# A change to a kernel

A Trainium2 kernel in raw Bass. Each change is traced through the code before it is run; then its result is given, and at the end why.

## The inputs

From the reference program:

~~~python
kernel_name = 'mk_recurrent_d1_jaxref_r8_89405d'
_drawn_inputs = setup_inputs
def setup_inputs(seed: int=0):
    np.random.seed(seed)
    _w = jnp.asarray
    def _L0_attn_setup():
        import jax, jax.numpy as jnp
        import numpy as np
        D = 128
        H = 16
        DH = D // H
        key = jax.random.key(seed)
        ks = jax.random.split(key, 7)
        s = 0.02
        return {'z': jax.random.normal(ks[0], (8, 128, D), dtype=jnp.float32), 'ln_w': jnp.ones((D,), dtype=jnp.float32), 'ln_b': jnp.zeros((D,), dtype=jnp.float32), 'W_qkv': jax.random.normal(ks[1], (D, 3 * D), dtype=jnp.float32) * s, 'b_qkv': jnp.zeros((3 * D,), dtype=jnp.float32), 'W_proj': jax.random.normal(ks[2], (D, D), dtype=jnp.float32) * s, 'b_proj': jnp.zeros((D,), dtype=jnp.float32)}
    _L0_attn_in = _L0_attn_setup()
    def _L0_ffn_setup():
        import jax, jax.numpy as jnp
        import numpy as np
        from jax import lax
        D = 128
        H = 512
        E = 8
        TOPK = 2
        key = jax.random.key(seed)
        ks = jax.random.split(key, 7)
        s = 0.02
        return {'x': jax.random.normal(ks[0], (2, 256, D), dtype=jnp.float32), 'W1': jax.random.normal(ks[1], (E, D, H), dtype=jnp.float32) * s, 'b1': jnp.zeros((E, H), dtype=jnp.float32), 'W2': jax.random.normal(ks[2], (E, H, D), dtype=jnp.float32) * s, 'b2': jnp.zeros((E, D), dtype=jnp.float32), 'Wr': jax.random.normal(ks[3], (D, E), dtype=jnp.float32) * s, 'br': jnp.zeros((E,), dtype=jnp.float32)}
    _L0_ffn_in = _L0_ffn_setup()
    _d = {'L0_attn_z': _L0_attn_in['z'], 'L0_attn_ln_w': _L0_attn_in['ln_w'], 'L0_attn_ln_b': _L0_attn_in['ln_b'], 'L0_attn_W_qkv': _L0_attn_in['W_qkv'], 'L0_attn_b_qkv': _L0_attn_in['b_qkv'], 'L0_attn_W_proj': _L0_attn_in['W_proj'], 'L0_attn_b_proj': _L0_attn_in['b_proj'], 'L0_ffn_W1': _L0_ffn_in['W1'], 'L0_ffn_b1': _L0_ffn_in['b1'], 'L0_ffn_W2': _L0_ffn_in['W2'], 'L0_ffn_b2': _L0_ffn_in['b2'], 'L0_ffn_Wr': _L0_ffn_in['Wr'], 'L0_ffn_br': _L0_ffn_in['br']}
    _x0 = _d['L0_attn_z']
    _d['L0_attn_z'] = jax.random.normal(jax.random.fold_in(jax.random.key(seed), 1), (4, 1024, 128), dtype=_x0.dtype)
    del _x0
    return _d
def setup_inputs(seed=0):
    import zlib
    import numpy as np
    out = dict(_drawn_inputs(seed))
    spreads = {'L0_attn_ln_w': (1.0, 0.6),
     'L0_attn_ln_b': (0.0, 0.8),
     'L0_attn_b_qkv': (0.0, 0.8),
     'L0_attn_b_proj': (0.0, 0.8),
     'L0_ffn_b1': (0.0, 0.8),
     'L0_ffn_b2': (0.0, 0.1),
     'L0_ffn_br': (0.0, 0.1)}
    factors = {'L0_attn_W_qkv': 8.0, 'L0_attn_W_proj': 8.0, 'L0_ffn_W1': 2.961, 'L0_ffn_W2': 2.671}
    for name, (base, spread) in spreads.items():
        noise = np.random.default_rng([zlib.crc32(name.encode()), seed]).standard_normal(out[name].shape)
        drawn = base * np.exp(spread * noise) if base else spread * noise
        out[name] = jnp.asarray(drawn.astype(out[name].dtype))
    for name, factor in factors.items():
        out[name] = (out[name] * factor).astype(out[name].dtype)
    return out
~~~

## The kernel

This version passes the check below. Parts that the changes do not touch are left out, as marked.

~~~python
from contextlib import ExitStack
import concourse.bass as bass
from concourse import mybir
ALU = mybir.AluOpType
ACT = mybir.ActivationFunctionType
AX = mybir.AxisListType
F32 = mybir.dt.float32
F32R = mybir.dt.float32r
BF16 = mybir.dt.bfloat16
I32 = mybir.dt.int32
P = 128
TG = 512
TT = TG // P
PARTS = 3
SLOTS = 6
Q_PARTS = (0, 1, 2, 0, 1, 0)
K_PARTS = (0, 1, 0, 1, 0, 2)
HALF = 64
VC = 32
# ... lines 20 to 22 left out
class Chain:
    def __init__(self, eng, sem):
        self.eng, self.sem, self.n = eng, sem, 0
# ... lines 26 to 28 left out
    def sync(self):
        self.eng.wait_ge(self.sem, self.n)
    def end(self):
        self.sync()
        self.eng.sem_inc(self.sem, -self.n)
# ... lines 34 to 39 left out
def attention_and_experts(nc, x, ln_w, ln_b, w_qkv, b_qkv, w_proj, b_proj, w1, b1, w2, b2, w_r, b_r, out):
    B, N, D = x.shape
    E, _, HID = w1.shape
    H = 16
    DH = D // H
    SCALE = float(DH) ** -0.5
    NG = B * N // TG
    HC = HID // P
    HT = E * HC
    KT = N // P
    NT = N // P
    RAW = 8
    LAG = 8
    PAIRS = B * H // 2
    PB = H // 2
    QROWS = DH * SLOTS
    SROWS = QROWS + PARTS
    VR = DH + 1
    PR = 4
    MXR = 3
    SC = HID // P - 1
    HS = E * SC
    HR = 4
    FR = 3
    WBR = 4
    NM = 2 * PARTS * NT
    assert D == P and N % TG == 0 and N // TG == 2 and HID % P == 0 and SROWS <= HALF
    x_g = x.rearrange("b (g t p) d -> (b g) p t d", p=P, t=TT)
    out_g = out.rearrange("b (g t p) d -> (b g) p t d", p=P, t=TT)
    q_dram = nc.dram_tensor("q_rows_dram", (B, D, SLOTS, N), BF16, kind="Internal").ap()
    k_dram = nc.dram_tensor("k_rows_dram", (B, D, SLOTS, N), BF16, kind="Internal").ap()
    w_dram = nc.dram_tensor("expert_w_dram", (NG, TT, E, P), F32, kind="Internal").ap()
    m_dram = nc.dram_tensor("neg_max_dram", (PAIRS, NM, P), BF16, kind="Internal").ap()
    with ExitStack() as ctx:
# ... lines 74 to 77 left out
        xh = sb("xn_t_hi", [P, NG, TG], F32R)
        xl = sb("xn_t_lo", [P, NG, TG], F32R)
        ffn = sb("ffn_t", [P, NG, TG])
# ... lines 81 to 83 left out
        q_m = sb("q_max_stack", [P, 2, N], BF16)
        k_m = sb("k_max_stack", [P, 2, N], BF16)
# ... lines 86 to 88 left out
        mx = sb("neg_max_half", [P, MXR, 2, 2 * NT])
        nm = sb("neg_max_rest", [P, 2, 2, NT])
        nmp = sb("neg_max_parts", [P, 2, 2, PARTS, NT], BF16)
# ... lines 92 to 99 left out
        wbc = fs("expert_w_bc", [P, WBR, TG])
        hh = fs("h_hi", [P, HR, TG], F32R)
        hl = fs("h_lo", [P, HR, TG], F32R)
        h32 = fs("h_split", [P, FR, TG])
        hf = fs("h_full", [P, 2, TG])
        prod = fs("prod", [P, 2, TG])
        acc = fs("acc", [P, TG])
        xz = fs("xz", [P, TT, D])
        xnT = fs("xn_t", [P, TG])
        znT = fs("zn_t", [P, TG])
        qkf = fs("qk_full", [P, 2, TG])
        qkp = fs("qk_parts", [P, 2, PARTS, TG], BF16)
        wqkv_sb = fs("wqkv_sb", [P, 3 * D])
        wr_sb = fs("wr_sb", [P, E])
        bv_bc = fs("bv_bc", [P, D])
        br_bc = fs("br_bc", [P, E])
        st1 = fs("bn_parts", [P, TT, 6])
        mv = fs("mean_var", [P, TT, 2])
        nwt = fs("newton", [P, 5, TT])
        guess = fs("guess", [P, TT], I32)
        lg = fs("logits", [P, TT, E])
        top = fs("top8", [P, TT, 8])
        rt = fs("router", [P, 6, TT, E])
        rs = fs("router_sum", [P, 2, TT])
        wT = fs("w_t", [TT * E, P])
        rows = acc[0:48, 0:P]
        ffn_ctx.close()
        w_raw = ffn
        att_ctx = ExitStack()
        ats = lambda name, shape, dt=F32: sb(name, shape, dt, att_ctx)
        p_sb = ats("p_ring", [P, PR, 2, 2, TG])
        wp_sb = ats("wp_sb", [P, D])
        o_sb = ats("o_sb", [P, 2, TG])
        rden = ats("rden", [P, 2, 2, 2, TT])
        msa = ats("msa", [P, B * NT, D])
        msaT = ats("msa_t", [P, 2, TG])
        y = ats("y", [P, NG, TG])
        x_out = ats("x_out", [P, NG, TT, D])
        att_ctx.close()
        psum = ctx.enter_context(nc.psum_tensor("psum", [P, 8 * TG], F32))
        bank = [psum[:, i * TG:(i + 1) * TG] for i in range(8)]
        b5, b6, b7 = bank[5], bank[4], bank[7]
        scores_bank = [psum[:, 2 * i * TG:(2 * i + 2) * TG] for i in range(2)]
        o_bank = bank[4]
        ring = [bank[5], bank[6], bank[7]]
        early_bank = psum[:, 6 * TG:8 * TG].rearrange("p (b k) -> p b k", b=2)
        MAXES = [(p, t, c) for p in range(PAIRS) for t in range(NT) for c in range(2)]
        EARLY = 8 * 2 * NT
        EARLY_PAIRS = EARLY // (2 * NT)
        BLOCKS = PAIRS * KT
        O_TURN = 5
# ... lines 151 to 160 stand in the diff
            ring_at[item] = len(RING)
# ... lines 162 to 177 stand in the diff
        EARLY_DONE = [EARLY_AT[(p + 1) * 2 * NT - 1] for p in range(EARLY_PAIRS)]
        EARLY_TURN = [2 * HT + 2, 2 * HT + 28, 3 * HT + 26, 4 * HT + 26, 5 * HT + 26, 6 * HT + 26, 7 * HT + 5, 8 * HT + 1]
        EARLY_MIN = [d + 2 for d in EARLY_DONE]
        def ring_bank(item):
            return ring[ring_at[item] % len(ring)]
        def ring_free(eng, item):
            at = ring_at[item] - len(ring)
            if at < 0:
# ... lines 186 to 192 stand in the diff
                eng.wait_ge(S("od"), k + 1)
        def maxes_of(p):
            m = (p + 1) * 2 * NT
            return m if m <= EARLY else EARLY + 2 * (m - EARLY)
        C_B1, C_B2 = 0, HT
        C_LNW, C_LNB, C_BQ, C_BK, C_BP = (HT + E + i for i in range(5))
        NROW = HT + E + 5
        BESIDE = NG - NG // B
        POOL_GATES = range(2 * BESIDE // 3)
        DVE_GATES = [g for g in range(NG) if g not in POOL_GATES]
        def col(i):
            return cols[:, i:i + 1]
        sems = {}
        def S(name):
            if name not in sems:
                sems[name] = sem("s_" + name)
            return sems[name]
        s_wbc = [sem(f"s_wbc{e}") for e in range(E)]
        def wait(eng, name, it, per, k):
            if isinstance(it, int):
                if it * per + k > 0:
                    eng.wait_ge(S(name), it * per + k)
            else:
                eng.wait_ge(S(name), it * per + k)
        def weights_lo(eng, n):
            e, slot = n // 2, n % RAW
            hi, lo = ((w1h, w1l), (w2h, w2l))[n % 2]
            eng.wait_ge(S("w_hi"), n + 1)
            w = HID if n % 2 == 0 else SC * D
            eng.tensor_tensor(lo[:, e, :], w_raw[:, slot, 0:w], hi[:, e, :].bitcast(F32), ALU.subtract)\
                .then_inc(S("w_lo_v" if n < RAW else "w_lo_p"), 1)
        def G(t, g):
            return t[:, g, :] if isinstance(g, int) else t[:, bass.ds(g, 1), :].rearrange("p a t -> p (a t)")
        def split(i):
            return i % HC < SC
        def nth(i):
            return (i // HC) * SC + min(i % HC, SC)
        def by_vector(i):
            return i % HC == 0
        def hl_done(eng, g, i):
# ... lines 233 to 236 left out
            if by_vector(i):
                eng.wait_ge(S("hl_v"), g * E + i // HC + 1)
            else:
                eng.wait_ge(S("hl_p"), (g * E + i // HC) * (SC - 1) + i % HC)
        def gelu_done(eng, g, i):
# ... lines 242 to 245 left out
            if split(i):
                eng.wait_ge(S("h32"), g * HS + nth(i) + 1)
            else:
                eng.wait_ge(S("hf"), g * E + i // HC + 1)
# ... lines 250 to 254 left out
        def prepare_first(pre, experts, extra=None, ahead=AHEAD):
            run_slots(range(HT), (pre(0), 0), (extra or {}, 0),
                      ({at: experts(0).get(k, []) for at, k in ahead.items()}, 0))
        def expert_phase(experts, pre, first=None, extra=None):
            full = range(HT)
            extra = extra or {}
            for g in range(NG):
                now = {k: steps for k, steps in experts(g).items() if g or k not in AHEAD.values()}
                plans = [(first or {}, 0)] if g == 0 else [(experts(g - 1), HT)]
                plans.append((extra, g * HT))
                if g + 1 < NG:
                    plans.append((pre(g + 1), 0))
                plans.append((now, 0))
# ... lines 268 to 270 left out
        def sp_weight(sp, n):
            e, slot = n // 2, n % RAW
            if n >= RAW:
                sp.wait_ge(S("w_lo_v"), n - RAW + 1)
            dst = w_raw[:, slot, :]
            if n % 2 == 0:
                sp.dma_start(dst, w1[e, :, :]).then_inc(S(f"w_raw{slot}"), 16)
            else:
                sp.dma_start(dst[:, 0:SC * D].rearrange("p (c d) -> p c d", c=SC),
                             w2[e, 0:SC * P, :].rearrange("(c p) d -> p c d", p=P)).then_inc(S(f"w_raw{slot}"), 16)
# ... lines 281 to 287 left out
            sp.dma_start(dst.rearrange("t e p -> (t e) p"), wT[:, :]).then_inc(S("w_st"), 16)
        def sp_store_qk(sp, g):
            b, half = g // 2, g % 2
            tokens = slice(half * TG, (half + 1) * TG) if isinstance(g, int) else bass.ds(half * TG, TG)
            def batch(t):
                return t[b] if isinstance(g, int) else t[bass.ds(b, 1)].rearrange("a r i t -> (a r) i t")
            wait(sp, "qp", g, 2, 1)
            dst = batch(q_dram)[:, :, tokens]
            sp.dma_start(dst[:, 0:3, :], qkp[:, 0, :, :]).then_inc(S("qp_st"), 16)
            sp.dma_start(dst[:, 3:5, :], qkp[:, 0, 0:2, :]).then_inc(S("qp_st"), 16)
            sp.dma_start(dst[:, 5:6, :], qkp[:, 0, 0:1, :]).then_inc(S("qp_st"), 16)
            wait(sp, "qp", g, 2, 2)
            dst = batch(k_dram)[:, :, tokens]
            sp.dma_start(dst[:, 0:2, :], qkp[:, 1, 0:2, :]).then_inc(S("qp_st"), 16)
            sp.dma_start(dst[:, 2:4, :], qkp[:, 1, 0:2, :]).then_inc(S("qp_st"), 16)
            sp.dma_start(dst[:, 4:6, :], qkp[:, 1, 0:3:2, :]).then_inc(S("qp_st"), 16)
        def sp_wbc(sp, g, e):
            if e == 0:
                wait(sp, "w_st", g, 16, 16)
            wait(sp, "stt", g, E, e + 1 - WBR)
            src = w_dram[g, :, e, :] if isinstance(g, int) else \
                w_dram[bass.ds(g, 1), :, e, :].rearrange("a t p -> (a t) p")
            sp.dma_start(wbc[:, e % WBR, :].rearrange("p (t c) -> p t c", t=TT), src.partition_broadcast(P))\
                .then_inc(s_wbc[e], 16)
        def sp_rows(sp, p, q_to, k_to, name):
            b, slot = p // PB, p % 2
            for hh in range(2):
                h = 2 * (p % PB) + hh
                for t, to in ((q_dram, q_to), (k_dram, k_to)):
                    rows_of = t[b].rearrange("(h d) s t -> h (d s) t", d=DH)[h]
                    sp.dma_start(to[HALF * hh:HALF * hh + QROWS, slot, :], rows_of).then_inc(S(f"{name}{slot}"), 16)
        def sp_store_max(sp, p):
            sp.wait_ge(S("mTc"), p + 1)
            sp.dma_start(m_dram[p], nmT[:, p % 2, :]).then_inc(S(f"m_st{p % 2}"), 16)
        def sp_load_max(sp, p):
            slot = p % 2
            sp.wait_ge(S(f"m_st{slot}"), 16 * (p // 2 + 1))
            for hh in range(2):
                sp.dma_start(q_s[HALF * hh + QROWS:HALF * hh + SROWS, slot, :],
                             m_dram[p].rearrange("(h i t) c -> h i (t c)", h=2, i=PARTS)[hh])\
# ... lines 328 to 334 stand in the diff
                sp.wait_ge(S("S"), 2 * KT * (p - 1))
            sp_rows(sp, p, q_s, k_s, "st")
        @block.sync
        def _(sp):
            sp_load_x(sp, 0)
            for r0, r1, src in ((0, HT, b1.rearrange("e (c p) -> (e c) p", p=P)), (HT, HT + E, b2),
                                (C_LNW, C_LNW + 1, ln_w.rearrange("(a p) -> a p", a=1)),
                                (C_LNB, C_LNB + 1, ln_b.rearrange("(a p) -> a p", a=1)),
                                (C_BQ, C_BQ + 2, b_qkv[0:2 * D].rearrange("(a p) -> a p", p=P)),
                                (C_BP, C_BP + 1, b_proj.rearrange("(a p) -> a p", a=1))):
                sp.dma_start(rows[r0:r1, :], src).then_inc(S("rows"), 16)
            sp.dma_start(wqkv_sb[:, :], w_qkv).then_inc(S("const"), 16)
            sp.dma_start(wr_sb[:, :], w_r).then_inc(S("const"), 16)
            sp.dma_start(bv_bc[:, :], b_qkv[2 * D:3 * D].partition_broadcast(P)).then_inc(S("const"), 16)
            sp.dma_start(br_bc[:, :], b_r.partition_broadcast(P)).then_inc(S("const"), 16)
            for n in range(RAW):
                sp_weight(sp, n)
            sp_load_x(sp, 1)
            def spread_w(g, es=range(E)):
                for e in es:
                    sp_wbc(sp, g, e)
            sp.dma_start(w2f[:, :, :], w2.rearrange("e (c p) d -> p e c d", p=P)[:, :, SC, :]).then_inc(S("w2f"), 16)
            for n in range(RAW, RAW + 3):
                sp_weight(sp, n)
            sp_store_w(sp, 0)
            spread_w(0, range(WBR))
            for n in range(RAW + 3, 2 * E):
                sp_weight(sp, n)
            sp_store_qk(sp, 0)
            spread_w(0, range(WBR, E))
            for g in range(1, NG):
                sp_store_w(sp, g)
                sp_store_qk(sp, g)
                if g == 1:
                    sp.wait_ge(S("ones"), 1)
                    sp.wait_ge(S("qp_st"), 2 * QP_ST)
                    for p in range(2):
                        sp_max_rows(sp, p)
                if g in (2, 3):
# ... lines 374 to 386 left out
            sp_max_rows(sp, EARLY_PAIRS + 1)
# ... lines 388 to 392 left out
            for n in range(BLOCKS):
# ... lines 394 to 398 left out
                for q in range(EARLY_PAIRS, PAIRS):
# ... lines 400 to 409 left out
            for slot in range(2):
                sp.wait_ge(S(f"m_st{slot}"), PAIRS // 2 * 16)
        @block.gpsimd
        def _(pool):
            for n, t in enumerate((ident, ident_b)):
# ... lines 415 to 434 left out
            def neg_parts(p):
                slot = p % 2
# ... lines 437 to 439 left out
                r = nm[:, slot, :, :]
                part = [nmp[:, slot, :, i, :] for i in range(PARTS)]
# ... lines 442 to 467 left out
            def experts(g):
# ... lines 469 to 475 left out
                def low_h(i):
                    def step():
# ... lines 478 to 481 left out
                        pool.tensor_tensor(hl[:, (g * HS + j) % HR, :], h32[:, (g * HS + j) % FR, :],
                                           hh[:, (g * HS + j) % HR, :].bitcast(F32), ALU.subtract)\
# ... lines 484 to 486 left out
                for i in range(HT):
                    if split(i) and not by_vector(i):
                        plan.setdefault(i, []).append(low_h(i))
# ... lines 490 to 494 left out
            expert_phase(experts, pre,
                         first={2 * (n - RAW) + 4: [lambda n=n: weights_lo(pool, n)] for n in range(RAW, 2 * E)},
                         extra={EARLY_MIN[p] + 1: [lambda p=p: neg_parts(p)] for p in range(EARLY_PAIRS)})
            pool.wait_ge(S("m2"), NG * HT)
            pool.wait_ge(S("acc"), NG * (E - 1))
            for p in range(EARLY_PAIRS, PAIRS):
                g = p - EARLY_PAIRS
# ... lines 502 to 505 left out
            for k, g in enumerate(POOL_GATES):
# ... lines 507 to 510 left out
        def _(act):
            act.wait_ge(S("cols_t"), 1)
            act.activation(cols[:, 0:NROW], b7[:, 0:NROW], ACT.Copy).then_inc(S("cols"), 1)
            def weights_hi(n):
                e, slot = n // 2, n % RAW
                hi = (w1h, w2h)[n % 2]
                act.wait_ge(S(f"w_raw{slot}"), 16 * (n // RAW + 1))
                w = HID if n % 2 == 0 else SC * D
                act.activation(hi[:, e, :], w_raw[:, slot, 0:w], ACT.Copy).then_inc(S("w_hi"), 1)
# ... lines 520 to 554 left out
            def experts(g):
                def gelu(i):
                    def step():
# ... lines 558 to 567 left out
                        act.activation(hh[:, (g * HS + j) % HR, :], up, ACT.Gelu, bias=col(C_B1 + i))\
                            .then_inc(S("hh"), 1)
# ... lines 570 to 574 left out
            def neg_max_t(p, early=False):
                m_tr = (b5 if early else ring_bank(("mT", p)))[0:NM, 0:P // 2].bitcast(BF16)
# ... lines 577 to 583 left out
            expert_phase(experts, pre, first={2 * (n - RAW) + 2: hi([n]) for n in range(RAW, 2 * E)},
                         extra={EARLY_TURN[p] + 1: [lambda p=p: neg_max_t(p, early=True)] for p in range(EARLY_PAIRS)})
# ... lines 586 to 590 left out
            for n in range(BLOCKS):
# ... lines 592 to 607 left out
        def _(pe):
            pe.wait_ge(S("ident"), 2)
            pe.wait_ge(S("rows"), 6 * 16)
            pe.transpose(b7[:, 0:NROW], rows[0:NROW, :], ident[0:NROW, 0:NROW]).then_inc(S("cols_t"), 1)
# ... lines 612 to 651 left out
                    m.then_inc(S("v"), 1)
                return {9: [t1], 12: [logits], 15: [t2], 18: [qk], 21: [w_t], 25: [v]}
            def experts(g):
                def up(i):
                    def step():
                        if i == 0:
                            wait(pe, "xl", g, 1, 1)
                        if isinstance(g, int) and g == 0 and i % HC == 0:
                            n = 2 * (i // HC) + 2
                            pe.wait_ge(S("w_lo_v" if n <= RAW else "w_lo_p"), n if n <= RAW else n - RAW)
                        gelu_done(pe, g, i - 2)
                        e, c = i // HC, i % HC
                        o = bank[i % 2][:, :]
                        ws = slice(c * P, (c + 1) * P)
                        pe.matmul(o, w1h[:, e, ws], G(xh, g), start=True, stop=False)
                        pe.matmul(o, w1l[:, e, ws], G(xh, g), start=False, stop=False)
                        pe.matmul(o, w1h[:, e, ws], G(xl, g), start=False, stop=True).then_inc(S("h"), 1)
                    return step
                def down(i):
                    def step():
                        e, c = i // HC, i % HC
                        if c == 0:
                            wait(pe, "stt", g, E, e - 1)
                        o = bank[2 + e % 2][:, :]
                        ws = slice(c * D, (c + 1) * D)
                        if not split(i):
                            wait(pe, "hf", g, E, e + 1)
                            if isinstance(g, int) and g == 0 and e == 0:
                                pe.wait_ge(S("w2f"), 16)
                            pe.matmul(o, w2f[:, e, :], hf[:, e % 2, :], start=False, stop=True).then_inc(S("m2"), 1)
                            return
                        j = nth(i)
                        at = (g * HS + j) % HR
                        wait(pe, "hh", g, HS, j + 1)
                        pe.matmul(o, w2h[:, e, ws], hh[:, at, :], start=(c == 0), stop=False)
                        pe.matmul(o, w2l[:, e, ws], hh[:, at, :], start=False, stop=False)
                        hl_done(pe, g, i)
                        pe.matmul(o, w2h[:, e, ws], hl[:, at, :], start=False, stop=False).then_inc(S("m2"), 1)
                    return step
                plan = {i: [up(i)] for i in range(HT)}
# ... lines 692 to 719 stand in the diff
                    pe.wait_ge(S("wT"), min(NG, (EARLY_TURN[p] - 22) // HT + 2))
                else:
                    ring_free(pe, ("mT", p))
                m_tr = (b5 if early else ring_bank(("mT", p)))[0:NM, 0:P // 2].bitcast(BF16)
                pe.transpose(m_tr, nmp[:, p % 2, :, :, :].rearrange("p h i t -> p (h i t)"), ident_b[:, :])\
# ... lines 725 to 736 stand in the diff
                if s > 1:
                    pe.wait_ge(S("P"), s - 1)
# ... lines 739 to 749 stand in the diff
                pe.wait_ge(S("P"), 2 * n + 2)
                if kt == 0:
                    if p > 0:
                        pe.wait_ge(S("oe"), p)
                    else:
                        pe.wait_ge(S("o_zero"), 1)
                for hh in range(2):
                    for a in range(2):
                        at = VC * (2 * hh + a)
                        i = pe.matmul(o_bank[at:at + VR, :], v_sb[:, b * KT + kt, 2 * (p % PB) + hh, :],
                                      p_sb[:, n % PR, a, hh, :], start=(kt == 0), stop=(kt == KT - 1),
                                      skip_group_check=True)
                i.then_inc(S("PV"), 1)
            def o_t(p):
                pe.wait_ge(S("oe"), p + 1)
                to = o_bank
                if p + 1 < PAIRS:
                    ring_free(pe, ("oT", p))
                    to = ring_bank(("oT", p))
                for j in range(TT):
                    i = pe.transpose(to[:, j * P:(j + 1) * P], o_sb[:, p % 2, j * P:(j + 1) * P], ident[:, :])
# ... lines 771 to 777 stand in the diff
                wait(pe, "tmc", 0, 0, g - 1)
                for t in range(TT):
                    m = pe.transpose(bank[5 + g % 2][:, t * P:(t + 1) * P], msa[:, g * TT + t, :], ident[:, :])
                m.then_inc(S("tm"), 1)
            def project(g):
                if g == 0:
                    pe.wait_ge(S("wp"), 16)
                wait(pe, "tmc", 0, 0, g + 1)
                wait(pe, "y", 0, 0, g)
                pe.matmul(bank[7][:, :], wp_sb[:, :], msaT[:, g % 2, :], start=True, stop=True)\
                    .then_inc(S("tp"), 1)
            def y_turn(g):
                if g in POOL_GATES:
                    wait(pe, "yg_p", 0, 0, POOL_GATES.index(g) + 1)
                else:
                    wait(pe, "yg_v", 0, 0, DVE_GATES.index(g) + 1)
                wait(pe, "ty", 0, 0, g + 1 - len(ring))
                if g == 2:
                    pe.wait_ge(S("y"), NG)
                for t in range(TT):
                    m = pe.transpose(ring[g % len(ring)][:, t * P:(t + 1) * P], y[:, g, t * P:(t + 1) * P],
                                     ident[:, :])
                m.then_inc(S("tt"), 1)
            ends = {}
            for g in range(BESIDE):
                ends.setdefault(2 * g, []).append(lambda g=g: msa_turn(g))
                ends.setdefault(2 * g + 2, []).append(lambda g=g: project(g))
            pe.wait_ge(S("h32"), NG * HS)
# ... lines 806 to 827 stand in the diff
            pv(BLOCKS - 1)
            for at in range(2 * (BLOCKS - TAIL), 2 * BESIDE + 2):
                for step in ends.get(at, []):
                    step()
            o_t(PAIRS - 1)
            for step in (msa_turn, project, y_turn):
                for g in range(0 if step is y_turn else BESIDE, NG):
                    step(g)
        @block.vector
        def _(dve):
            ch = Chain(dve, S("dve_own"))
            def guess_rsqrt(g, k):
                def step():
                    v, y, hv = (nwt[:, i, :] for i in (0, 1 if k == 1 else 4, 2))
                    if k == 1:
                        ch.mark(dve.tensor_scalar(v, mv[:, :, 1], EPS, None, ALU.add))
                    else:
                        r = nwt[:, 1, :]
                        ch.mark(dve.tensor_tensor(v, mv[:, :, 1], r, ALU.mult))
                        ch.sync()
                        ch.mark(dve.tensor_tensor(v, v, r, ALU.mult))
                        ch.sync()
                        ch.mark(dve.tensor_scalar(v, v, EPS, None, ALU.add))
                    ch.sync()
                    ch.mark(dve.tensor_scalar(guess[:, :], v.bitcast(I32), 1, None, ALU.logical_shift_right))
                    ch.mark(dve.tensor_scalar(hv, v, -0.5, None, ALU.mult))
                    ch.sync()
                    dve.tensor_scalar(y.bitcast(I32), guess[:, :], -1.0, float(RSQRT_GUESS), ALU.mult, ALU.add)\
                        .then_inc(S("guess"), 1)
                    if isinstance(g, int) and g == 0:
                        newton(k)
                return step
            def newton(k):
                y, hv, a = (nwt[:, i, :] for i in (1 if k == 1 else 4, 2, 3))
                dve.wait_ge(S("guess"), k)
                for n in range(NEWTON):
                    ch.mark(dve.tensor_tensor(a, y, y, ALU.mult))
                    ch.sync()
                    ch.mark(dve.tensor_tensor(a, a, hv, ALU.mult))
                    ch.sync()
# ... lines 868 to 884 left out
            def pre(g):
# ... lines 886 to 921 left out
                def router_sum():
# ... lines 923 to 925 left out
                    ch.mark(dve.tensor_reduce(rs[:, 0, :], rt[:, 3, :, :], AX.X, ALU.add))
# ... lines 927 to 934 left out
                def first(w):
# ... lines 936 to 950 left out
                                      bv_bc[:, :].rearrange("p (h d) -> p h d", h=H).unsqueeze(1)
                                      .broadcast_to([P, TT, H, DH]), ALU.add).then_inc(S("vd"), 1)
                return {0: [x_here, spread(0, 1)], 1: [spread(1, 4)], 3: [moments, guess_rsqrt(g, 1)],
                        7: [normalise, guess_rsqrt(g, 2)], 11: [high_x], 12: [low_x], 15: [router_top],
                        17: [router_weights], 18: [router_sum], 19: [router_done],
                        20: [first(0)], 21: [first(1)], 24: [second(0)], 25: [second(1)], 28: [values]}
            def experts(g):
                def low_h(i):
                    def step():
                        j = nth(i)
                        wait(dve, "h32", g, HS, j + 1)
                        before = chunk(j - HR) if j >= HR else chunk(j - HR + HS) - HT
                        wait(dve, "m2", g, HT, before + 1)
                        dve.tensor_tensor(hl[:, (g * HS + j) % HR, :], h32[:, (g * HS + j) % FR, :],
                                          hh[:, (g * HS + j) % HR, :].bitcast(F32), ALU.subtract)\
                            .then_inc(S("hl_v"), 1)
                    return step
                def combine(e):
                    def step():
                        wait(dve, "m2", g, HT, (e + 1) * HC)
                        if isinstance(g, int):
                            dve.wait_ge(s_wbc[e], 16 * (g + 1))
                        else:
                            dve.wait_ge(s_wbc[e], 16 * g + 16)
                        if e == 0:
                            wait(dve, "acc", g, E - 1, 0)
                        if e > 2:
                            wait(dve, "acc", g, E - 1, e - 2)
                        dst = prod[:, e % 2, :] if e else acc[:, :]
                        dve.scalar_tensor_tensor(dst, bank[2 + e % 2][:, :], col(C_B2 + e), wbc[:, e % WBR, :],
                                                 ALU.add, ALU.mult).then_inc(S("stt"), 1)
                    return step
                def total():
                    wait(dve, "stt", g, E, E)
                    wait(dve, "acc", g, E - 1, E - 2)
                    dve.tensor_tensor(G(ffn, g), acc[:, :], prod[:, (E - 1) % 2, :], ALU.add).then_inc(S("acc"), 1)
                plan = {4 * e + 7: [combine(e)] for e in range(E)}
                plan[4 * E + 5] = [total]
                for i in range(HT):
# ... lines 990 to 1001 stand in the diff
                if p > 1:
                    dve.wait_ge(S("nmp"), p - 1)
                halves = [mx[:, p % MXR, c, :].rearrange("p (h t) -> p h t", h=2) for c in range(2)]
                dve.tensor_tensor(nm[:, p % 2, :, :], halves[0], halves[1], ALU.min).then_inc(S("mn"), 1)
            def early_max(m):
                def step():
                    p, t, c = MAXES[m]
                    if p >= MXR and (t, c) == (0, 0):
                        dve.wait_ge(S("mn"), p - MXR + 1)
                    dve.wait_ge(S("M"), m + 1)
                    dve.tensor_reduce(mx[:, p % MXR, c, :].rearrange("p (h t) -> p h t", h=2)[:, :, t],
                                      early_bank, AX.X, ALU.max,
                                      negate=True).then_inc(S("R"), 1)
                return step
            def lo(ns):
                return [lambda n=n: weights_lo(dve, n) for n in ns]
            beside = {}
            for m in range(EARLY):
                beside.setdefault(EARLY_AT[m], []).append(early_max(m))
            for p in range(EARLY_PAIRS):
                beside.setdefault(EARLY_MIN[p], []).append(lambda p=p: half_min(p))
            prepare_first(pre, experts, {12: lo(range(2)), 14: lo([2]), 17: lo([3]), 21: lo(range(4, RAW))}, AHEAD_V)
            expert_phase(experts, pre, extra=beside)
            def head_out(p):
                b, h0 = p // PB, 2 * (p % PB)
                dve.wait_ge(S("ot"), p + 1)
                turned = (ring_bank(("oT", p)) if p + 1 < PAIRS else o_bank)[:, :]\
                    .rearrange("p (j h a r) -> p h a j r", h=2, a=2, r=VC)
                dve.reciprocal(rden[:, p % 2, :, :, :], turned[:, :, :, :, DH]).then_inc(S("rd"), 1)
                dve.wait_ge(S("rd"), p + 1)
                for hh in range(2):
                    at = (h0 + hh) * DH
                    dst = msa[:, b * NT:(b + 1) * NT, at:at + DH].rearrange("p (a j) d -> p a j d", a=2)
                    i = dve.tensor_tensor(dst, turned[:, hh, :, :, 0:DH], rden[:, p % 2, hh, :, :].unsqueeze(3)
                                          .broadcast_to([P, 2, TT, DH]), ALU.mult)
                i.then_inc(S("od"), 1)
            def msa_copy(g):
                wait(dve, "tm", 0, 0, g + 1)
                wait(dve, "tp", 0, 0, g - 1)
                dve.tensor_copy(msaT[:, g % 2, :], bank[5 + g % 2][:, :]).then_inc(S("tmc"), 1)
            def sum_y(g):
                wait(dve, "tp", 0, 0, g + 1)
                wait(dve, "xf", 0, 0, g + 1)
                dve.scalar_tensor_tensor(y[:, g, :], bank[7][:, :], col(C_BP), y[:, g, :],
                                         ALU.add, ALU.add).then_inc(S("y"), 1)
            def gate_y(g):
                wait(dve, "gate", 0, 0, g + 1)
                wait(dve, "y", 0, 0, g + 1)
                dve.tensor_tensor(y[:, g, :], y[:, g, :], ffn[:, g, :], ALU.mult).then_inc(S("yg_v"), 1)
            def finish(g):
                if g == 0:
                    wait(dve, "tx", 0, 0, 16 * NG)
                wait(dve, "tt", 0, 0, g + 1)
                dst = x_out[:, g, :, :]
                dve.tensor_tensor(dst, ring[g % len(ring)][:, :].rearrange("p (t d) -> p t d", d=D), dst, ALU.add)\
                    .then_inc(S("ty"), 1)
            ends = {}
            for g in range(BESIDE):
                ends.setdefault(2 * g, []).append(lambda g=g: msa_copy(g))
                ends.setdefault(2 * g + 2, []).append(lambda g=g: sum_y(g))
# ... lines 1062 to 1081 stand in the diff
                for step in ends.get(at, []):
                    step()
            head_out(PAIRS - 1)
            for g in range(BESIDE, NG):
                msa_copy(g)
            for g in range(BESIDE, NG):
                sum_y(g)
            for g in range(NG):
                if g in DVE_GATES:
                    gate_y(g)
                if g:
                    finish(g - 1)
            finish(NG - 1)
_INS = ["L0_attn_z", "L0_attn_ln_w", "L0_attn_ln_b", "L0_attn_W_qkv", "L0_attn_b_qkv", "L0_attn_W_proj",
        "L0_attn_b_proj", "L0_ffn_W1", "L0_ffn_b1", "L0_ffn_W2", "L0_ffn_b2", "L0_ffn_Wr", "L0_ffn_br"]
def kernel(**inputs):
    import numpy as _np
    import concourse.bacc as _bacc
    from concourse import mybir as _mybir
    from concourse.bass_utils import run_bass_kernel_spmd as _run
    nc = _bacc.Bacc("TRN2", target_bir_lowering=False, num_devices=1)
    arrays, args = {}, []
    for name in _INS:
        a = _np.ascontiguousarray(inputs[name])
        arrays[f"in_{name}_dram"] = a
        args.append(nc.dram_tensor(f"in_{name}_dram", a.shape, _mybir.dt.from_np(a.dtype), kind="ExternalInput").ap())
    shape = inputs["L0_attn_z"].shape
    args.append(nc.dram_tensor("out_0_dram", shape, _mybir.dt.float32, kind="ExternalOutput").ap())
    attention_and_experts(nc, *args)
    r = _run(nc, [arrays], core_ids=[0])
    return r.results[0]["out_0_dram"]
~~~

## The check

Each version is built for the chip and then run in the instruction-level simulator with its race detector on. The run must end, and the outputs must be finite and agree with the reference within bounds. A version can fail by a data race, a semaphore race, a deadlock, NaN or inf, wrong values, a read of memory that it has not written, or a refusal by the build. The simulator fills memory that was never written with NaN and refuses most reads of bytes that still belong to an earlier tile.

## Change 1, to the kernel above

~~~diff
--- before.py
+++ after.py
@@ -151,10 +151,11 @@
         MAX_BLOCKS = BLOCKS - 2 * KT
         RING = []
         ring_at = {}
-        def max_upto(n):
-            return min(len(MAXES), EARLY + -(-(n * (len(MAXES) - EARLY)) // MAX_BLOCKS))
+        SINGLES = [m + (hh,) for m in MAXES[EARLY:] for hh in (1, 0)]
+        def singles_upto(n, half):
+            return min(len(SINGLES), -(-((2 * n + half) * len(SINGLES)) // (2 * MAX_BLOCKS)))
         def done_block(p):
-            return next(n for n in range(BLOCKS) if max_upto(n + 1) >= (p + 1) * 2 * NT)
+            return next(n for n in range(BLOCKS) if singles_upto(n + 1, 0) >= 4 * NT * (p + 1 - EARLY_PAIRS))
         min_at = {done_block(p) + 1: p for p in range(EARLY_PAIRS, PAIRS)}
         turn_at = {done_block(p) + 2: p for p in range(EARLY_PAIRS, PAIRS)}
         def on_ring(item):
@@ -162,16 +163,16 @@
             RING.append(item)
         def block_items(n):
             p, kt = divmod(n, KT)
-            maxes = [("max", m, hh) for m in range(max_upto(n), max_upto(n + 1)) for hh in range(2)]
+            halves = [[("max", u) for u in range(singles_upto(n, a), singles_upto(n, a + 1))] for a in range(2)]
             turns = []
             if n in turn_at:
                 turns.append(("mT", turn_at[n]))
             if kt == O_TURN and p > 0:
                 turns.append(("oT", p - 1))
-            return maxes, turns
+            return halves, turns
         for n in range(BLOCKS):
-            maxes, turns = block_items(n)
-            for item in maxes[:2] + turns + maxes[2:]:
+            halves, turns = block_items(n)
+            for item in halves[0] + turns + halves[1]:
                 on_ring(item)
         TAIL = BLOCKS - KT + O_TURN + 1
         EARLY_AT = [HT + 4 + (27 * m) // 16 for m in range(EARLY)]
@@ -186,7 +187,7 @@
                 return
             kind, k = RING[at][:2]
             if kind == "max":
-                eng.wait_ge(S("R"), EARLY + 2 * (k - EARLY) + RING[at][2] + 1)
+                eng.wait_ge(S("R"), EARLY + k + 1)
             elif kind == "mT":
                 eng.wait_ge(S("mTc"), k + 1)
             else:
@@ -328,7 +329,7 @@
                     .then_inc(S(f"m_ld{slot}"), 16)
         def sp_max_rows(sp, p):
             if p > 1:
-                sp.wait_ge(S("M"), (p - 1) * 2 * NT)
+                sp.wait_ge(S("M"), maxes_of(p - 2))
             sp_rows(sp, p, q_m, k_m, "mst")
         def sp_score_rows(sp, p):
             if p > 1:
@@ -692,28 +693,30 @@
                 for i in range(HT):
                     plan.setdefault(i + 3, []).append(down(i))
                 return plan
-            def max_scores(m, early=False):
+            def max_matmul(to, p, t, c, hh):
+                slot = p % 2
+                rows = slice(HALF * hh, HALF * hh + QROWS)
+                return pe.matmul(to, q_m[rows, slot, t * P:(t + 1) * P], k_m[rows, slot, c * TG:(c + 1) * TG],
+                                 start=True, stop=True)
+            def early_scores(m):
                 p, t, c = MAXES[m]
-                slot = p % 2
                 if (t, c) == (0, 0):
-                    pe.wait_ge(S(f"mst{slot}"), 64 * (p // 2 + 1))
-                if early:
-                    if m > 0:
-                        pe.wait_ge(S("R"), m)
-                elif m == EARLY:
+                    pe.wait_ge(S(f"mst{p % 2}"), 64 * (p // 2 + 1))
+                if m > 0:
+                    pe.wait_ge(S("R"), m)
+                for hh in range(2):
+                    i = max_matmul(early_bank[:, hh, :], p, t, c, hh)
+                i.then_inc(S("M"), 1)
+            def max_scores(u):
+                p, t, c, hh = SINGLES[u]
+                if (t, c, hh) == (0, 0, 1):
+                    pe.wait_ge(S(f"mst{p % 2}"), 64 * (p // 2 + 1))
+                if u == 0:
                     pe.wait_ge(S("R"), EARLY)
                     pe.wait_ge(S("mTc"), EARLY_PAIRS)
                     pe.wait_ge(S("vd"), NG)
-                for hh in range(2):
-                    if early:
-                        to = early_bank[:, hh, :]
-                    else:
-                        ring_free(pe, ("max", m, hh))
-                        to = ring_bank(("max", m, hh))
-                    rows = slice(HALF * hh, HALF * hh + QROWS)
-                    i = pe.matmul(to[:, :], q_m[rows, slot, t * P:(t + 1) * P],
-                                  k_m[rows, slot, c * TG:(c + 1) * TG], start=True, stop=True)
-                i.then_inc(S("M"), 1)
+                ring_free(pe, ("max", u))
+                max_matmul(ring_bank(("max", u))[:, :], p, t, c, hh).then_inc(S("M"), 1)
             def m_t(p, early=False):
                 pe.wait_ge(S("nmp"), p + 1)
                 if early:
@@ -725,12 +728,12 @@
                     .then_inc(S("mT"), 1)
             beside = {}
             for m in range(EARLY):
-                beside.setdefault(EARLY_AT[m], []).append(lambda m=m: max_scores(m, early=True))
+                beside.setdefault(EARLY_AT[m], []).append(lambda m=m: early_scores(m))
             for p in range(EARLY_PAIRS):
                 beside.setdefault(EARLY_TURN[p], []).append(lambda p=p: m_t(p, early=True))
             prepare_first(pre, experts)
             expert_phase(experts, pre, extra=beside)
-            def scores(s):
+            def scores(s, singles):
                 n, a = divmod(s, 2)
                 p, kt = divmod(n, KT)
                 slot = p % 2
@@ -739,11 +742,16 @@
                 if (kt, a) == (0, 0):
                     pe.wait_ge(S(f"st{slot}"), 64 * (p // 2 + 1))
                     pe.wait_ge(S(f"m_ld{slot}"), 32 * (p // 2 + 1))
-                for hh in range(2):
+                units = [u for _, u in singles]
+                first = 1 - SINGLES[units[0]][3] if units else 0
+                for k, hh in enumerate((first, 1 - first)):
                     rows = slice(HALF * hh, HALF * hh + SROWS)
                     i = pe.matmul(scores_bank[s % 2][:, hh * TG:(hh + 1) * TG], k_s[rows, slot, kt * P:(kt + 1) * P],
                                   q_s[rows, slot, a * TG:(a + 1) * TG], start=True, stop=True)
-                i.then_inc(S("S"), 1)
+                    if k:
+                        i.then_inc(S("S"), 1)
+                    for u in units[k::2]:
+                        max_scores(u)
             def pv(n):
                 p, kt = divmod(n, KT)
                 b = p // PB
@@ -771,7 +779,7 @@
                 i.then_inc(S("ot"), 1)
             def msa_turn(g):
                 if g == 0:
-                    pe.wait_ge(S("R"), EARLY + 2 * (len(MAXES) - EARLY))
+                    pe.wait_ge(S("R"), EARLY + len(SINGLES))
                     pe.wait_ge(S("mTc"), PAIRS)
                     pe.wait_ge(S("od"), PAIRS - 1)
                 wait(pe, "od", 0, 0, (g // 2 + 1) * PB)
@@ -806,22 +814,18 @@
             pe.wait_ge(S("hf"), NG * E)
             for n in range(BLOCKS):
                 p, kt = divmod(n, KT)
-                maxes, turns = block_items(n)
+                halves, turns = block_items(n)
                 at = 2 * (n - TAIL)
-                scores(2 * n)
-                if maxes:
-                    max_scores(maxes[0][1])
+                scores(2 * n, halves[0])
                 for kind, k in turns:
                     m_t(k) if kind == "mT" else o_t(k)
                 for step in ends.get(at, []):
                     step()
                 if n == 0:
                     pe.wait_ge(S("stt"), NG * E)
-                scores(2 * n + 1)
+                scores(2 * n + 1, halves[1])
                 if n > 1:
                     pv(n - 2)
-                if len(maxes) > 2:
-                    max_scores(maxes[2][1])
                 for step in ends.get(at + 1, []):
                     step()
             pv(BLOCKS - 2)
@@ -990,12 +994,12 @@
                     if split(i) and by_vector(i):
                         plan.setdefault(i, []).append(low_h(i))
                 return plan
-            def row_max(m, side):
-                p, t, c = MAXES[m]
-                if p >= MXR and (t, c, side) == (0, 0, 0):
+            def row_max(u):
+                p, t, c, hh = SINGLES[u]
+                if (t, c, hh) == (0, 0, 1):
                     dve.wait_ge(S("mn"), p - MXR + 1)
-                dve.wait_ge(S("M"), m + 1)
-                dve.tensor_reduce(mx[:, p % MXR, c, side * NT + t:side * NT + t + 1], ring_bank(("max", m, side)), AX.X, ALU.max,
+                dve.wait_ge(S("M"), EARLY + u + 1)
+                dve.tensor_reduce(mx[:, p % MXR, c, hh * NT + t:hh * NT + t + 1], ring_bank(("max", u)), AX.X, ALU.max,
                                   negate=True).then_inc(S("R"), 1)
             def half_min(p):
                 dve.wait_ge(S("R"), maxes_of(p))
@@ -1062,20 +1066,20 @@
             dve.wait_ge(S("vd"), NG)
             dve.memset(o_bank[:, :], 0.0).then_inc(S("o_zero"), 1)
             for n in range(BLOCKS):
-                maxes, turns = block_items(n)
+                halves, turns = block_items(n)
                 p, kt = divmod(n, KT)
                 at = 2 * (n - TAIL)
                 if n in min_at:
                     half_min(min_at[n])
-                for kind, m, side in maxes[:2]:
-                    row_max(m, side)
+                for _, u in halves[0]:
+                    row_max(u)
                 for kind, k in turns:
                     if kind == "oT":
                         head_out(k)
                 for step in ends.get(at, []):
                     step()
-                for kind, m, side in maxes[2:]:
-                    row_max(m, side)
+                for _, u in halves[1]:
+                    row_max(u)
                 for step in ends.get(at + 1, []):
                     step()
             for at in range(2 * (BLOCKS - TAIL), 2 * BESIDE + 2):
~~~

### Trace

1. The diff, in order.
- Schedule helpers: `max_upto` gives way to `SINGLES` and `singles_upto`; `done_block` is rewritten.
- `block_items` returns two halves plus turns. `RING` items become `("max", u)`.
- `ring_free`: new threshold on `R`.
- `sp_max_rows`: new threshold on `M`.
- PE: `max_scores` splits into `max_matmul`, `early_scores` and a one-half `max_scores(u)`, with `M` incremented per half. `scores` interleaves max matmuls between its two matmuls and may swap `hh`.
- `msa_turn`: total for `R`. PE block loop: new calls.
- DVE: `row_max(u)` and its loop.

2. Constants. B=4 and N=1024 give NG=8, KT=NT=8, PAIRS=32, BLOCKS=256, MAX_BLOCKS=240. `len(MAXES)`=512 and EARLY=128, so `SINGLES` has 768 entries. `singles_upto(n, half)` is ceil(1.6·(2n+half)), capped at 768. Block 0: half 0 has u=0,1 and half 1 has u=2,3 (ceil 3.2 = 4). Block 1: u=4 (ceil 4.8 = 5), then u=5,6 (ceil 6.4 = 7). Block 239 ends at 1.6·480 = 768. A half never gets more than two units. Half 2 of block n equals half 0 of block n+1, so none is skipped or repeated.

3. Does `done_block` move? For pair p, k=p-7, the test is ceil(3.2(n+1)) ≥ 32k. At n+1=10k it is exactly 32k; at 10k-1 it is 32k-3. The old test, ceil(1.6(n+1)) ≥ 16k, gave 16k-1 at 10k-1. Both give 10k-1: block 9 for pair 8, block 239 for pair 31. `min_at` and `turn_at` therefore keep their values, and omitted code using them sees the same blocks.

4. Is PE issue order the ring order? Ring order is `halves[0] + turns + halves[1]`. PE calls `scores(2 * n, halves[0])`, turns, then `scores(2 * n + 1, halves[1])`. Inside, `units[k::2]` with at most two units issues unit 0 after the first score matmul and unit 1 after the second, in order. DVE walks halves[0], oT, halves[1]. The orders agree. A third unit would have broken this, and step 2 excludes it.

5. Semaphore `M`. Early: 128 increments, one per m, after both matmuls. Late: one per u. DVE waits `EARLY + u + 1`, so u=0 needs 129 and u=767 needs 896. The increment sits on the max matmul itself, and the Trainium skill's TensorE page says matmuls start and complete in program order, so the count covers that unit. `sp_max_rows(p)`: `maxes_of(0)`=16 for p=2; `maxes_of(7)`=128 for p=9; `maxes_of(8)`=160 for p=10, which is all 32 singles of pair 8; p=31 uses `maxes_of(29)`=832, the end of pair 29. So the overwritten `q_m`/`k_m` slot has no pending reader.

6. Semaphore `R`. Early 128, late one per u, with DVE the only incrementer shown. `ring_free` for a max item k waits 128+k+1, the increment of exactly that reduce. `half_min(8)` waits 160, pair 8's end, and stands at block 10 before u=32. `msa_turn` waits 128+768=896, the old value too.

7. First ring uses. u=0,1,2 have `at < 0`. u=0 waits `R` 128, `mTc` 8 and `vd` 8 first, closing the earlier users of banks 5, 6 and 7; u=1 and u=2 follow on the same queue. u=3 goes to bank 5 and waits `R` ≥ 129, so u=0 has been reduced. Block 1: u=4 goes to bank 6 after u=1's `R` ≥ 130.

8. Indices and `mx`. u even has hh=1 and u odd has hh=0; the tuple is (p,t,c,hh). The first unit of each pair is (0,0,1), and both the `mst` wait on PE and the `mn` wait on DVE test that tuple. `row_max` writes column `hh * NT + t`, matching the old `side * NT + t`. `mx` has three slots: pair 8 waits `mn` ≥ 6, so pair 5, its predecessor in slot 2, has been read by `half_min`. The reduce reads one 512-column bank into a [P,1] output, as before.

9. Scores banks. Does ACT see both halves when `S` rises? The increment is on the k=1 matmul. With `first`=1 (u odd leading, as block 1's half 1 with u=5,6: hh=0 leads), the order is hh=1 score, max hh=0, hh=0 score with increment, max hh=1. In-order completion covers the first score. Each half still writes `hh * TG`, its own bank, and `P` ≥ s-1 guards reuse. Adjacent matmuls that use row halves 0 and 64 are in different banks: scores 0–3, ring 5–7. The PSUM page's warning on two row tiles in one bank is therefore not met; bank reuse on the ring passes through a consumer wait.

10. Deadlock: a ring wait can now stand between the two score matmuls, before `S` rises. Can the release depend on that `S`? A max release is a DVE reduce, needing `M` of an earlier matmul and whatever stands ahead of it on DVE. An oT release is `head_out`, needing `ot`, issued earlier. For mT the release is `mTc` on ACT. Block 21 has both turns: ring 68, mT(9), oT(1), 69, 70. u=69 waits for u=68; u=70 waits for mT(9), but it is `units[1]`, after the `S` increment of that scores call. Block 11 has mT(8) only: `singles_upto` 36, 37, 39, so ring 35's successors are 36, mT, 37, 38, then u=39 in block 12. u=39 waits for mT(8) before `S` of s=24. ACT needs to issue the copy in block 11, or at least before its exp of s=24; ACT's block loop is left out, so its placement is unseen. PE issues mT between s=22 and s=23, and `turns` belongs to block 11, so nothing printed makes it depend on s=24.

11. Pair starts. u=32j begins block 10j, inside scores(20j), with an `mst` wait. Pair 10 at block 20 needs `M` ≥ 160, reached in block 9, leaving ten blocks for the loads. SP's score-row wait for p=3, `S` ≥ 32, is met by block 15. No cycle is visible, though the SP loop's lines are left out. At block 0, `st0` and `m_ld0` are waited before, and u=0's waits on `R`, `mTc` and `vd` name only expert-phase work already ahead on DVE and ACT.

12. Tail. For n ≥ 240 `units` is empty, `first`=0, and scores behave as before. mT(31) stands in block 241; `ends` begin at block 254, `msa_turn(0)` meets `od` ≥ 31 after oT(30) in block 253. No max units overlap the bank 5–7 reuse.

13. Builder. `max_matmul` returns the instruction and both callers increment on it; operands are the old bf16 slices of 48 rows. `early_bank[:, hh, :]` is already two-dimensional. All names are defined before use; no printed line still uses `max_upto`.

14. Weighing. Counts, ring order and thresholds all agree. The riskiest new access is a max matmul into a ring bank in the middle of a score pair; `eng.wait_ge(S("R"), EARLY + k + 1)` closes it for data. The residual doubt is the unseen ACT placement of the mT copy. The forecast is a pass.

Verdict before the run: it passes the check (chance of passing: 88 in 100).

### Result

The version passed the check. It also gave the right result on a Trainium2 chip.

## Why change 1 passed

A near version failed with a data race:

~~~text
PsumBankConflict: PSUM bank conflict (core 0): DVE READ(psum) and the earlier PE WRITE(psum) both use PSUM bank 7, partitions 0-31, and nothing orders them: the earlier instruction is PE instruction #1840 and engine DVE is only synchronized with PE instructions through #1838.
Prior Instruction I-7840 :  PE Matmult wait:S[s_R]>=131 out=[dt.float32@psum_set+3584:[[4096, 128], [1, 512]]] in=[dt.bfloat16@k_max_stack_set:[[2048, 48], [1, 512]], dt.bfloat16@q_max_stack_set+128:[[2048, 48], [1, 128]]] start_tensor_calc=True stop_tensor_calc=True tile_size=(64, 128) tile_position=(0, 0)  update:S[s_M]++1
[cut]
~~~

From that version to this one:

~~~diff
--- before.py
+++ after.py
@@ -743,11 +743,13 @@
                     pe.wait_ge(S(f"st{slot}"), 64 * (p // 2 + 1))
                     pe.wait_ge(S(f"m_ld{slot}"), 32 * (p // 2 + 1))
-                for hh in range(2):
+                units = [u for _, u in singles]
+                first = 1 - SINGLES[units[0]][3] if units else 0
+                for k, hh in enumerate((first, 1 - first)):
                     rows = slice(HALF * hh, HALF * hh + SROWS)
                     i = pe.matmul(scores_bank[s % 2][:, hh * TG:(hh + 1) * TG], k_s[rows, slot, kt * P:(kt + 1) * P],
                                   q_s[rows, slot, a * TG:(a + 1) * TG], start=True, stop=True)
-                    if hh:
+                    if k:
                         i.then_inc(S("S"), 1)
-                    for _, u in [item for item in singles if SINGLES[item[1]][3] != hh]:
+                    for u in units[k::2]:
                         max_scores(u)
             def pv(n):
~~~

The easiest place to break is the match between the order in which PE issues max matmuls and the order in which DVE counts them. DVE reads unit u after `dve.wait_ge(S("M"), EARLY + u + 1)`, a bare count, so the matmuls must increment `M` in u order.

`for u in units[k::2]` keeps this with at most two units per half, and `first = 1 - SINGLES[units[0]][3]` turns the score halves round instead.

The near version kept scores at hh=0, 1 and picked units by `SINGLES[item[1]][3] != hh`. In block 1, half 1 holds u=5 (hh=0) and u=6 (hh=1), so PE issued u=6 first. That increment brought `M` to 134, exactly DVE's threshold for u=5, and DVE read bank 7 while u=5 could still be writing.

The message fits: bank 7, `wait:S[s_R]>=131` (`ring_free` behind u=2), `tile_position=(0, 0)` (hh=0), and q offset 128 (t=1). The order score, u=6, score, u=5 likely gives #1838 as u=6; #1840 is u=5.

The order rule comes from the code's counts and the message. In-order matmul completion is from the Trainium skill's TensorE page.

The trace in hindsight. Steps 4 and 5 decided it: issue order equals ring order with at most two units per half, and `M` sits on each matmul, so `EARLY + u + 1` names one unit. Step 9 works through u=5,6, the pair that the near version swapped, but does not name that swap as the danger.

Step 14 ranks a ring write inside a score pair as the riskiest access; the count order was the closer risk.

Step 10 rested on the left-out ACT loop for `mTc`, and step 11 on left-out SP lines. The simulator pass settles both for the deadlock that they feared, and the chip run gave the right result.

To carry over. When a change interleaves per-unit matmuls with other work, and the consumer waits on one shared count such as `EARLY + u + 1`, list the producer's issue order for halves that begin with either parity and check that it equals the consumer's unit order.
